# A change to a kernel

A Trainium2 kernel in raw Bass. Each change is traced through the code before it is run; then its result is given, and at the end why.

## The inputs

The reference program's inputs, by name, type and shape:

~~~text
L0_attn_hidden_states: float32 [16, 512, 128]
L0_attn_w_attn: float32 [384, 128]
L0_attn_b_attn: float32 [384]
L0_attn_w_proj: float32 [128, 128]
L0_attn_b_proj: float32 [128]
L0_ffn_Wg: float32 [128, 8]
L0_ffn_bg: float32 [8]
L0_ffn_W1: float32 [8, 128, 512]
L0_ffn_b1: float32 [8, 512]
L0_ffn_W2: float32 [8, 512, 128]
L0_ffn_b2: float32 [8, 128]
L1_attn_w_Q: float32 [128, 128]
L1_attn_w_K: float32 [128, 128]
L1_attn_w_V: float32 [128, 128]
L1_ffn_w_gate: float32 [352, 128]
L1_ffn_w_up: float32 [352, 128]
L1_ffn_w_down: float32 [128, 352]
~~~

## The kernel

This version passes the check below. Parts that the changes do not touch are left out, as marked.

~~~python
from contextlib import ExitStack
import concourse.bass as bass
from concourse import mybir
P = 128
F32 = mybir.dt.float32
BF16 = mybir.dt.bfloat16
U32 = mybir.dt.uint32
I32 = mybir.dt.int32
ALU = mybir.AluOpType
ACT = mybir.ActivationFunctionType
X_AXIS = mybir.AxisListType.X
S = 512
TT = S // P
E = 128
H = 16
D = E // H
G = 4
HG = H // G
VW = 32
PARTS = 3
MAXROW = 96
HALF = P // 2
SLAB = PARTS * D
MAX_ROWS = (MAXROW, 32)
# ... lines 25 to 31 left out
QUADS = G * TT
# ... lines 33 to 37 left out
    def sb(self, name, shape, dt=F32):
        return self.ctx.enter_context(self.nc.sbuf_tensor(name, shape, dt))
    def sem(self, name):
        return self.ctx.enter_context(self.nc.semaphore(name))
def stack_parts(sp, stacks, scratch, g, stacked):
    for which, stack in enumerate(stacks):
# ... lines 44 to 46 left out
            def copy(row, part, step, blocks):
                sp.dma_start(stack[row:row + blocks * D, slots:slots + 2, :].rearrange("p h t -> p (h t)"),
                             bass.AP(scratch.tensor, base + part * P * S, [[step * P * S, blocks], [H * S, D], [1, 2 * S]])
                             ).then_inc(stacked, 16)
# ... lines 51 to 65 left out
NE = 8
FC = 4
HID = 352
CHUNKS = [(c, min(P, HID - c)) for c in range(0, HID, P)]
BLOCK = 16
# ... lines 71 to 74 left out
class Quantiser:
    def __init__(self, nc, tmp, step, rows, nblocks):
        self.nc, self.step, self.rows, self.nblocks = nc, step, rows, nblocks
        self.amax, self.scale, self.over_scale, self.inv = (tmp["scales"][0:rows, k, 0:nblocks] for k in range(4))
        self.q, self.c = (tmp[name][0:rows, 0:nblocks * BLOCK] for name in ("quotient", "rounder"))
        self.tmp = tmp
    def blocks(self, a):
        return a.rearrange("p (b k) -> p b k", k=BLOCK)
    def over(self, per_block):
        return per_block.unsqueeze(2).broadcast_to([self.rows, self.nblocks, BLOCK])
    def largest(self, src, part=0, parts=1):
        n = self.nblocks // parts
        return self.nc.vector.tensor_reduce(self.amax[:, part * n:(part + 1) * n], src.rearrange("p (b k) -> p b k", k=BLOCK),
                                            X_AXIS, ALU.max, apply_absolute_value=True)
    def divisor(self, dve, base):
        dve.wait_ge(self.step, (base + 1))
        self.nc.vector.tensor_scalar(self.over_scale, self.amax, SIXTH_AND_MORE, 1e-12, ALU.mult, ALU.max
                                     ).then_inc(self.step, 1)
    def inverse(self, dve, base):
        dve.wait_ge(self.step, (base + 2))
        self.nc.vector.reciprocal(self.inv, self.over_scale).then_inc(self.step, 1)
    def quotient(self, dve, base, src):
        dve.wait_ge(self.step, (base + 3))
        self.nc.vector.tensor_tensor(self.blocks(self.q), self.blocks(src), self.over(self.inv), ALU.mult).then_inc(self.step, 1)
    def sizes(self, act, base, sized):
        act.wait_ge(self.step, (base + 4))
        self.nc.scalar.activation(self.c, self.q, ACT.Abs, scale=UP).then_inc(sized, 1)
    def sizes_by_bits(self, dve, base, sized, n):
        dve.wait_ge(self.step, (base + 4))
        self.nc.vector.tensor_scalar(self.c.bitcast(I32), self.q.bitcast(I32), 0x7FFFFFFF, None, ALU.bitwise_and).then_inc(sized, 1)
        dve.wait_ge(sized, 2 * n + 1)
        self.nc.vector.tensor_scalar(self.c, self.c, UP, None, ALU.mult).then_inc(sized, 1)
    def raised(self, dve, sized, n):
        dve.wait_ge(sized, n)
        self.nc.vector.scalar_tensor_tensor(self.q, self.c, LEAST, self.q, ALU.max, ALU.add).then_inc(self.step, 1)
    def lowered(self, dve, base, rounded):
        dve.wait_ge(self.step, (base + 5))
        self.nc.vector.scalar_tensor_tensor(self.q, self.c, LEAST, self.q, ALU.max, ALU.subtract).then_inc(rounded, 1)
    def scales(self, eng, base, scaled):
        eng.wait_ge(self.step, (base + 1))
        eng.tensor_scalar(self.scale, self.amax, -1.0 / 6.0, -1e-12, ALU.mult, ALU.min).then_inc(scaled, 1)
    def dequantised(self, eng, dst):
        return eng.tensor_tensor(self.blocks(dst), self.blocks(self.q), self.over(self.scale), ALU.mult)
# ... lines 118 to 125 left out
ST = STEP * TT
TILE = 256
LANES = 4
# ... lines 129 to 133 left out
class Uses:
    def __init__(self, NB, middle, end, ring_of, first, last, ahead, only, pairs):
        self.NB, self.ahead, self.only = NB, ahead, only
        self.at = {}
# ... lines 138 to 141 left out
        for s in range(first, last):
            for j in range(HG):
                if j == HG // 2:
                    if self.max_quad(s) is not None and pairs:
                        for pair in range(2):
                            use("s", ("max", self.max_quad(s), pair))
# ... lines 148 to 154 left out
                use(ring_of[key[0]], key)
    def max_quad(self, s):
        return s if 0 <= s < QUADS * self.NB else None
    def exp_quad(self, s):
# ... lines 159 to 167 stand in the diff
def routed_rows(NB):
    return NB * S + TILE
def expert_tiles(NB):
    most = 2 * NB * S // TILE + NE - 1
# ... lines 172 to 174 left out
def layer_zero(nc, m, psum, dram, NB):
    wqk, wv, x = m["wqk0"], m["wv0"], m["x"]
    ident, ident_bf = m["ident"], m["ident_bf"]
    s_banks, t_banks, pv_bank = psum[0:S_BANKS], psum[S_BANKS:S_BANKS + T_BANKS], psum[7]
    scratch = dram["scratch"]
    LN = 7
    F = 12
# ... lines 182 to 187 left out
    MIDDLE = [("rowmax", g, 4 * g + 6) for g in range(G)] + [("out", g, F + 4 * g + 6) for g in range(G)] + [
        ("xnT", 0, -18), ("attnT", 0, F + 20), ("x2T", 0, F + 29)]
    END = [("v", 0, -3), ("qk", 0, -14), ("qk", 1, -13), ("proj", 0, F + 21), ("gate", 0, F + 31), ("rank", 0, F + 36),
           ("count", 0, F + 39)]
    ACT_WORK = [("normalise2", 0, F + 26), ("normalise2", 1, F + 27), ("ratio", 0, F + 34)]
    DVE_WORK = [("clear_keys", 0, -25), ("key_rows", 0, -22), ("first_normalise", 0, -21), ("second_keys", 0, -20),
# ... lines 194 to 196 left out
    POOL_WORK = [("split_max", g, 4 * g + 4) for g in range(G)]
# ... lines 198 to 201 left out
    SP_WORK = [("max_out", g, 4 * g + 7) for g in range(G)] + [("parts", 0, -11), ("parts", 1, -9)]
# ... lines 203 to 212 left out
    FIRST, LAST = -30, QUADS * (NB - 1) + F + 40
    uses = Uses(NB, MIDDLE, END, RING, FIRST, LAST, F, ONLY, False)
    at, due = uses.at, uses.due
# ... lines 216 to 218 left out
    with ExitStack() as ctx:
        mem = Mem(nc, ctx)
        sb = lambda name, shape, dt=F32: mem.sb("l0_" + name, shape, dt)
        sem = lambda name: mem.sem("l0_" + name)
        q_stack, k_stack, v_aug = m["q_stack"], m["k_stack"], m["v_aug"]
        probs = sb("probs", [P, PSLOTS, S])
        stats, mean_var, rstd = sb("stats", [P, TT, 6]), sb("mean_var", [P, TT, 2]), sb("rstd", [P, 4, TT])
        xn, xnT = sb("xn", [P, TT, E]), sb("xnT", [P, S])
# ... lines 227 to 232 left out
        oT, recip, attn = sb("oT", [P, S]), sb("recip", [P, TT * HG]), sb("attn", [P, 2, TT, E])
# ... lines 234 to 239 left out
        gap, ratio, total, share = sb("gap", [P, ST]), sb("ratio", [P, ST]), sb("total", [P, ST]), sb("share", [P, ST, 2])
        selected, placed = sb("selected", [P, ST, 2, NE]), sb("placed", [P, ST, 2, NE])
        either, place = sb("either", [P, ST, NE], BF16), sb("place", [P, ST, NE])
        in_step, before = sb("in_step", [P, NE]), sb("before", [P, NE], BF16)
# ... lines 244 to 250 left out
        count, tiles, ends = sb("count", [P, NE]), sb("tiles", [P, NE]), sb("ends", [P, NE])
# ... lines 252 to 254 left out
        s_mm, s_read, t_mm, t_read = sem("s_mm"), sem("s_read"), sem("t_mm"), sem("t_read")
# ... lines 256 to 265 left out
        const, step, ratio_ready, slot_ready = sem("const"), sem("step"), sem("ratio_ready"), sem("slot_ready")
        scattered = [sem(f"scattered{i}") for i in range(4)]
        table, filled = sem("table"), sem("filled")
# ... lines 269 to 398 left out
                nc.gpsimd.tensor_tensor(r, var, m["minus_half"][:, 0:TT], ALU.pow).then_inc(step_, 1)
# ... lines 400 to 523 left out
            def t_bank(key):
                p = at[key]
                if p >= T_BANKS:
                    pe.wait_ge(t_read, p - T_BANKS + 1)
                return t_banks[p % T_BANKS]
# ... lines 529 to 1001 left out
def experts(nc, m, psum, dram, NB):
    ident = m["ident"]
# ... lines 1004 to 1010 left out
    with ExitStack() as ctx:
        mem = Mem(nc, ctx)
        sb = lambda name, shape, dt=F32: mem.sb("experts_" + name, shape, dt)
        sem = lambda name: mem.sem("experts_" + name)
# ... lines 1015 to 1021 left out
        fp4_tmp = {"scales": sb("fp4_scales", [P, 4, HID // BLOCK]), "quotient": sb("fp4_quotient", [P, HID]),
                   "rounder": sb("fp4_rounder", [P, HID])}
        loaded = [sem(f"loaded{k}") for k in range(LANES)]
        stored = [sem(f"stored{k}") for k in range(LANES)]
# ... lines 1026 to 1116 left out
        def _(dve):
# ... lines 1118 to 1140 left out
            def upper_constants(i):
                stack = (*m["k_stack"], *m["q_stack"])[i]
# ... lines 1143 to 1147 left out
            for j in range(-2, NJ):
# ... lines 1149 to 1153 left out
                if j >= 0:
                    e = dve.value_load(m["tile_expert"][0:1, j:j + 1], min_val=0, max_val=NE - 1)
                    dve.wait_ge(y_mm, j + 1)
                    if turn_of(j) is not None:
                        _, _, cols, rows_, dst = turns[turn_of(j)]
                        nc.vector.tensor_copy(dst, y_bank[j % 2][0:cols, TILE:TILE + rows_])
                    if j >= LANES:
                        dve.wait_ge(stored[j % LANES], 16 * (j // LANES))
                    nc.vector.tensor_tensor(y[j % LANES][:, :, :], y_bank[j % 2][:, 0:TILE].rearrange("p (s e) -> p s e", s=SUB),
                                            m["b2"][:, e, :].unsqueeze(1).broadcast_to([P, SUB, E]), ALU.add).then_inc(y_ready, 1)
# ... lines 1164 to 1167 left out
def layer_one(nc, m, psum, dram, NB, out):
    wqk, wv, x = m["wqk1"], m["wv1"], m["x"]
    ident, ident_bf = m["ident"], m["ident_bf"]
    s_pairs, t_banks, pv_bank = m["bank_pairs"], psum[4:4 + T_BANKS_1], psum[7]
    scratch = dram["scratch"]
    NC = len(CHUNKS)
# ... lines 1174 to 1196 stand in the diff
    with ExitStack() as ctx:
        mem = Mem(nc, ctx)
        sb = lambda name, shape, dt=F32: mem.sb("l1_" + name, shape, dt)
        sem = lambda name: mem.sem("l1_" + name)
        q_stack, k_stack, v_aug = m["q_stack"], m["k_stack"], m["v_aug"]
        probs = sb("probs", [P, PSLOTS, S])
        stats, mean_var, rstd = sb("stats", [P, TT, 6]), sb("mean_var", [P, TT, 2]), sb("rstd", [P, 4, TT])
        xn, xnT = sb("xn", [P, TT, E]), sb("xnT", [P, S])
# ... lines 1205 to 1210 left out
        oT, recip, attn = sb("oT", [P, S]), sb("recip", [P, TT * HG]), sb("attn", [P, 2, TT, E])
        slot_now, chosen_rows = sb("slot_now", [P, TT * 2], I32), sb("chosen_rows", [P, TT * 2, E])
        stats4, mean_var4, rstd4 = sb("stats4", [P, TT, 6]), sb("mean_var4", [P, TT, 2]), sb("rstd4", [P, 4, TT])
        xn4, xq, xqT = sb("xn4", [P, TT * E]), sb("xq", [P, TT * E]), sb("xqT", [P, S])
        h, hq, hqT = sb("h", [P, TT * HID]), sb("hq", [P, TT * HID]), sb("hqT", [P, NC, S])
        result = sb("result", [P, 2, S])
        x_scales, h_scales = sb("x_scales", [P, 4, S // BLOCK]), sb("h_scales", [P, 4, TT * HID // BLOCK])
        s_mm, s_read, t_mm, t_read = sem("s_mm"), sem("s_read"), sem("t_mm"), sem("t_read")
        stats_done, ln_step, xn_ready = sem("stats_done"), sem("ln_step"), sem("xn_ready")
        split_step, parts_out = sem("split_step"), sem("parts_out")
        stacked = [sem(f"stacked{g}") for g in range(G)]
        rowmax_step, max_rows = sem("rowmax_step"), sem("max_rows")
        pv_done, oT_ready, recip_done, x_done = sem("pv_done"), sem("oT_ready"), sem("recip_done"), sem("x_done")
        slot_copied, gathered, combined = sem("slot_copied"), sem("gathered"), sem("combined")
        stats4_done, ln4_step, xn4_ready = sem("stats4_done"), sem("ln4_step"), sem("xn4_ready")
        x_step, x_scaled, x_sized, x_rounded, x_quant = sem("x_step"), sem("x_scaled"), sem("x_sized"), sem("x_rounded"), sem("x_quant")
        h_step, h_scaled, h_sized, h_rounded, h_quant = sem("h_step"), sem("h_scaled"), sem("h_sized"), sem("h_rounded"), sem("h_quant")
# ... lines 1228 to 1233 stand in the diff
            return at[(kind, QUADS * b + TT * g + TT - 1, HG - 1 if kind == "exp" else 1)] + 1
        @block.sync
        def _(sp):
            def stack(b, g):
                sp.wait_ge(parts_out, 32 * (b + 1))
                if b >= 2:
                    sp.wait_ge(t_mm, group_end("exp", b - 2, g))
                stack_parts(sp, (q_stack[b % 2], k_stack[b % 2]), scratch, g, stacked[g])
            def parts(b, which):
# ... lines 1243 to 1245 left out
                dst = bass.AP(scratch.tensor, which * PARTS * P * S, [[S, P], [P * S, PARTS], [1, S]])
                sp.dma_start(dst, qk_parts[which][:, :, :]).then_inc(parts_out, 16)
            def max_out(b, g):
                sp.wait_ge(t_read, at[("rowmax", b, g)] + 1)
                stack_max(sp, q_stack[b % 2], rowmaxT, g, max_rows)
            def store(b):
# ... lines 1252 to 1257 stand in the diff
                        max_out(b, k)
                    if kind == "parts":
                        parts(b, k)
                    if kind == "stack":
# ... lines 1262 to 1269 stand in the diff
                if k == 0:
                    if b >= 1:
                        pool.wait_ge(gathered, 16 * 2 * TT * b)
                        pool.wait_ge(combined, 3 * b)
# ... lines 1274 to 1278 left out
            def combine(b, part):
                pair = chosen_rows[:, :, :].rearrange("p (t k) e -> p t k e", k=2)
# ... lines 1281 to 1284 left out
                else:
                    pool.wait_ge(combined, 3 * b + 1)
                    nc.gpsimd.tensor_tensor(pair[:, :, 0, :], pair[:, :, 0, :], pair[:, :, 1, :], ALU.add).then_inc(combined, 1)
                    pool.wait_ge(combined, 3 * b + 2)
                    xb = x[:, b, :].rearrange("p (t e) -> p t e", t=TT)
                    nc.gpsimd.tensor_tensor(xb, xb, pair[:, :, 0, :], ALU.add).then_inc(combined, 1)
# ... lines 1291 to 1299 left out
                nc.gpsimd.tensor_tensor(r, var, m["minus_half"][:, 0:TT], ALU.pow).then_inc(ln_step, 1)
# ... lines 1301 to 1317 left out
            def split(b, which):
# ... lines 1319 to 1330 left out
            def split_max(b, g):
                n = b * G + g
                src, parts, rest = rowmax[:, g % 2, :], rowmax_parts, rowmax_rest
# ... lines 1334 to 1345 left out
            def add_x(b):
# ... lines 1347 to 1349 left out
            def factors4(b):
# ... lines 1351 to 1357 left out
                nc.gpsimd.tensor_tensor(r, var, m["minus_half"][:, 0:TT], ALU.pow).then_inc(ln4_step, 1)
# ... lines 1359 to 1377 left out
            def add_down(b):
                pool.wait_ge(t_read, at[("down", b, 1)] + 1)
                nc.gpsimd.tensor_tensor(result[:, b % 2, :], result[:, b % 2, :], x[:, b, :], ALU.add).then_inc(added, 1)
            for s in slots:
                for kind, b, k in due(POOL_WORK, s):
# ... lines 1383 to 1398 left out
                    if kind == "xscales":
                        if b >= 1:
                            pool.wait_ge(x_quant, b)
                        xw.scales(pool, QUANT_STEPS * b, x_scaled)
                    if kind == "xq":
                        scaled_x(b)
                    if kind == "hscales":
                        if b >= 1:
                            pool.wait_ge(h_quant, b)
                        hw.scales(pool, QUANT_STEPS * b, h_scaled)
                    if kind == "hq":
# ... lines 1410 to 1415 stand in the diff
            def s_pair(key):
                p = at[key]
                if p >= S_PAIRS:
                    pe.wait_ge(s_read, p - S_PAIRS + 1)
                return s_pairs[p % S_PAIRS]
            def t_bank(key):
                p = at[key]
                if p >= T_BANKS_1:
                    pe.wait_ge(t_read, p - T_BANKS_1 + 1)
                return t_banks[p % T_BANKS_1]
            def scores_for_max(a, pair):
# ... lines 1427 to 1491 left out
            def gate(b, t):
# ... lines 1493 to 1495 left out
                nc.tensor.matmul(bank[:, 0:HID], xqT[:, t * P:(t + 1) * P], m["w_in_T"][:, 0, :],
                                 start=True, stop=True).then_inc(t_mm, 1)
            def up(b, k):
                pair = s_pair(("up", b, k))
                for i in range(2):
                    t = 2 * k + i
                    last = nc.tensor.matmul(pair[:, i * S:i * S + HID], xqT[:, t * P:(t + 1) * P], m["w_in_T"][:, 1, :],
                                            start=True, stop=True)
                last.then_inc(s_mm, 1)
            def turned_hq(b, k):
                c, r = CHUNKS[k]
                if k == 0:
                    pe.wait_ge(h_quant, b + 1)
                bank = t_bank(("turn", b, k))
                for t in range(TT):
                    last = nc.tensor.transpose(bank[0:r, t * P:(t + 1) * P], hq[:, t * HID + c:t * HID + c + r], ident[:, :])
                last.then_inc(t_mm, 1)
            def down(b, half):
                if half == 0:
                    pe.wait_ge(t_read, at[("turn", b, NC - 1)] + 1)
                bank = t_bank(("down", b, half))
                for i in range(TT // 2):
                    t = half * TT // 2 + i
                    for k, (c, r) in enumerate(CHUNKS):
# ... lines 1520 to 1525 stand in the diff
                    if j == HG // 2:
                        if a is not None:
                            for pair in range(2):
                                scores_for_max(a, pair)
                        for kind, b, k in due(MIDDLE, s):
                            if kind == "xnT":
                                turned_rows(b)
                            if kind == "rowmax":
                                turned_max(b, k)
                            if kind == "xqT":
# ... lines 1536 to 1541 stand in the diff
                    probs_v(uses.exp_quad(s - 1))
                for kind, b, k in due(END, s):
                    if kind == "out":
                        turned_out(b, k)
                    if kind == "qk":
                        project(b, k)
                    if kind == "v":
                        values(b)
                    if kind == "gate":
                        gate(b, k)
                    if kind == "up":
# ... lines 1553 to 1558 stand in the diff
                act.wait_ge(t_mm, at[key] + 1)
                return t_banks[at[key] % T_BANKS_1]
            def exp(a, j):
                bank = written(("exp", a, j))
                if a >= 2:
                    act.wait_ge(pv_done, a - 1)
                nc.scalar.activation(probs[:, (a * HG + j) % PSLOTS, :], bank[:, :], ACT.Exp, scale=SCALE).then_inc(t_read, 1)
            def read(kind, b, k):
                bank = written((kind, b, k))
                if kind == "xnT":
                    if b >= 1:
                        act.wait_ge(t_mm, at[("v", b - 1, 0)] + 1)
                        act.wait_ge(t_mm, at[("qk", b - 1, 1)] + 1)
                    nc.scalar.copy(xnT[:, :], bank[:, :]).then_inc(t_read, 1)
                if kind == "qk":
                    if b >= 1:
                        act.wait_ge(split_step, 8 * b - 4 + 4 * k)
                    nc.scalar.activation(qk_f[k][:, :], bank[:, :], ACT.Identity, bias=0.0).then_inc(t_read, 1)
                if kind == "v":
                    if b >= 2:
                        act.wait_ge(pv_done, QUADS * (b - 1))
                    nc.scalar.copy(v_aug[b % 2][:, :, :, 0:D], bank[:, :].rearrange("p (t h d) -> p t h d", t=TT, h=H)
                                   ).then_inc(t_read, 1)
                if kind == "rowmax":
                    if b > 0 or k > 0:
                        act.wait_ge(max_rows, 16 * MAX_DMAS * (b * G + k))
                    nc.scalar.copy(rowmaxT[:, :], bank[:, :].bitcast(BF16)[0:PARTS * HG * TT, 0:P]).then_inc(t_read, 1)
                if kind == "xqT":
                    if b >= 1:
                        act.wait_ge(s_mm, at[("up", b - 1, 1)] + 1)
                    nc.scalar.copy(xqT[:, :], bank[:, :]).then_inc(t_read, 1)
                if kind == "gate":
                    if b >= 1:
                        act.wait_ge(h_rounded, b)
                    nc.scalar.activation(h[:, k * HID:(k + 1) * HID], bank[:, 0:HID], ACT.Silu).then_inc(t_read, 1)
                if kind == "turn":
                    c, r = CHUNKS[k]
                    if b >= 1:
                        act.wait_ge(t_mm, at[("down", b - 1, 1)] + 1)
                    nc.scalar.copy(hqT[0:r, k, :], bank[0:r, :]).then_inc(t_read, 1)
                if kind == "down":
# ... lines 1600 to 1605 stand in the diff
                if n >= 1:
                    act.wait_ge(s_mm, at[("out", *divmod(n - 1, G))] + 1)
                nc.scalar.copy(oT[:, :], pv_bank[:, :]).then_inc(oT_ready, 1)
            def normalise4(b):
                act.wait_ge(ln4_step, LN * (b + 1))
                if b >= 1:
                    act.wait_ge(x_rounded, b)
                for t in range(TT):
# ... lines 1614 to 1619 stand in the diff
                        for kind, b, k in due(MIDDLE, s):
                            if RING[kind] == "t":
                                read(kind, b, k)
                    if j == 1 and uses.exp_quad(s - 2) is not None and uses.exp_quad(s - 2) % TT == TT - 1:
                        take_out(*divmod(uses.exp_quad(s - 2) // TT, G))
                    if uses.exp_quad(s) is not None:
                        exp(uses.exp_quad(s), j)
                for kind, b, k in due(END, s):
                    if RING[kind] == "t":
                        read(kind, b, k)
                for kind, b, k in due(ACT_WORK, s):
                    if kind == "normalise4":
                        normalise4(b)
                    if kind == "xsizes":
# ... lines 1634 to 1639 stand in the diff
                dve.wait_ge(s_mm, at[key] + 1)
                return s_pairs[at[key] % S_PAIRS]
            def take_max(a, pair):
                b, quad = divmod(a, QUADS)
                g, t = divmod(quad, TT)
                banks = written(("max", a, pair))
                if t == 0 and pair == 0 and b * G + g >= 2:
                    dve.wait_ge(rowmax_step, 4 * (b * G + g - 1))
                largest = rowmax[:, g % 2, :].rearrange("p (k i t) -> p i k t", k=2, t=TT)[:, pair, :, TT - 1 - t]
                nc.vector.tensor_reduce(largest, banks[:, :].rearrange("p (k n) -> p k n", k=2), X_AXIS, ALU.max).then_inc(s_read, 1)
            def read(kind, b, k):
                bank = written((kind, b, k))
                if kind == "out":
# ... lines 1653 to 1655 left out
                    if n >= 1:
                        dve.wait_ge(s_read, at[("out", *divmod(n - 1, G))] + 1)
                    nc.vector.reciprocal(r, o[:, :, :, D]).then_inc(recip_done, 1)
                    dve.wait_ge(recip_done, n + 1)
                    if k == 0 and b >= 2:
                        dve.wait_ge(x_done, b - 1)
                    dst = attn[:, b % 2, :, k * HG * D:(k + 1) * HG * D].rearrange("p t (j d) -> p t j d", j=HG)
                    nc.vector.tensor_tensor(dst, o[:, :, :, 0:D], r.unsqueeze(3).broadcast_to([P, TT, HG, D]),
                                            ALU.mult).then_inc(s_read, 1)
                if kind == "up":
                    tiles = h[:, 2 * k * HID:2 * (k + 1) * HID]
                    each = tiles.rearrange("p (t n) -> p t n", t=2)
                    dve.wait_ge(t_read, at[("gate", b, 2 * k + 1)] + 1)
                    nc.vector.tensor_tensor(each, each, bank[:, :].rearrange("p (t n) -> p t n", t=2)[:, :, 0:HID],
                                            ALU.mult).then_inc(s_read, 1)
                    dve.wait_ge(s_read, at[("up", b, k)] + 1)
                    if k == 0 and b >= 1:
                        dve.wait_ge(h_scaled, b)
# ... lines 1674 to 1679 stand in the diff
                    dve.wait_ge(done, 2 * b)
                dve.wait_ge(*ready)
                for t in range(TT):
                    last = nc.vector.bn_stats(into[:, t, :], x[:, b, t * E:(t + 1) * E])
                last.then_inc(done, 1)
                dve.wait_ge(done, 2 * b + 1)
# ... lines 1686 to 1691 stand in the diff
                        take_max(uses.max_quad(s), pair)
                for kind, b, k in due(END, s):
                    if RING[kind] == "s":
                        read(kind, b, k)
                for kind, b, k in due(DVE_WORK, s):
                    xb, hb = QUANT_STEPS * b, QUANT_STEPS * b
                    if kind == "stats":
                        statistics(b, stats_done, (combined, 3 * (b + 1)), stats, mean_var, (ln_step, LN * b))
                    if kind == "stats4":
                        statistics(b, stats4_done, (x_done, b + 1), stats4, mean_var4, (ln4_step, LN * b))
                    if kind == "xlargest":
# ... lines 1703 to 1705 left out
                        xw.largest(xn4[:, :]).then_inc(x_step, 1)
                        xw.divisor(dve, xb)
                    if kind == "xquotient":
                        xw.inverse(dve, xb)
                        if b >= 1:
                            dve.wait_ge(t_mm, at[("xqT", b - 1, 0)] + 1)
                        xw.quotient(dve, xb, xn4[:, :])
                    if kind == "xraised":
                        xw.raised(dve, x_sized, b + 1)
                    if kind == "xlowered":
                        xw.lowered(dve, xb, x_rounded)
                    if kind == "hinverse":
                        hw.divisor(dve, hb)
                        hw.inverse(dve, hb)
                    if kind == "hquotient":
                        if b >= 1:
                            dve.wait_ge(t_mm, at[("turn", b - 1, NC - 1)] + 1)
                        hw.quotient(dve, hb, h[:, :])
                    if kind == "hraised":
# ... lines 1725 to 1730 stand in the diff
        dram = dict(ins)
        dram["rows_in"] = nc.dram_tensor("rows_in", [NE * routed_rows(NB) + spare_tiles(NB) * TILE, E], F32, kind="Internal").ap()
        dram["rows_out"] = nc.dram_tensor("rows_out", [expert_tiles(NB), TILE, E], F32, kind="Internal").ap()
        dram["b1_by_expert"] = dram["b1"].rearrange("p (e c) -> p e c", e=NE)
        dram["scratch"] = nc.dram_tensor("scratch", [2, PARTS, P, S], BF16, kind="Internal").ap()
        m = {
            "x": mem.sb("x_res", [P, NB, S]),
            "ident": mem.sb("ident", [P, P]), "ident_bf": mem.sb("ident_bf", [P, P], BF16),
            "mask_rows_q": mem.sb("mask_rows_q", [P, S], BF16), "mask_rows_k": mem.sb("mask_rows_k", [P, P], BF16),
            "minus_half": mem.sb("minus_half", [P, 8]),
# ... lines 1741 to 1745 left out
            "w_in_T": mem.sb("w_in_T", [P, 2, HID]), "w_down_T": mem.sb("w_down_T", [P, len(CHUNKS), E]),
# ... lines 1747 to 1797 left out
~~~

## The check

Each version is built for the chip and then run in the instruction-level simulator with its race detector on. The run must end, and the outputs must be finite and agree with the reference within bounds. A version can fail by a data race, a semaphore race, a deadlock, NaN or inf, wrong values, a read of memory that it has not written, or a refusal by the build. The simulator fills memory that was never written with NaN and refuses most reads of bytes that still belong to an earlier tile. The race detector takes semaphore waits and drains, with what follows from them, as order. Queue order serves between TensorE's matmuls and transposes, except in the row-tile case below; on another engine it does not order a compute instruction's write after an earlier compute instruction's read, whatever the distance. It also counts as data races, when nothing orders them, two engines on one PSUM bank and 32-partition quadrant, reads included; two matmuls from different row tiles of one tiling mode into one bank and quadrant; and two Pool instructions in which different Q7 cores both read or both write the same 16 partitions, the cores being counted from each operand's start partition. A wait on an engine's compute instruction covers its earlier compute instructions. Most reads of SBUF or PSUM bytes last written under another tensor's name are refused, padding included.

## Change 1, to the kernel above

~~~diff
--- before.py
+++ after.py
@@ -159,9 +159,9 @@
         return self.max_quad(s - self.ahead)
     def due(self, table, s):
         found = []
-        for kind, k, offset in table:
+        for kind, k, offset, *batches in table:
             b, rest = divmod(s - offset, QUADS)
-            if rest == 0 and 0 <= b < self.NB and b in self.only.get(kind, (b,)):
+            if rest == 0 and 0 <= b < self.NB and b in self.only.get(kind, (b,)) and (not batches or b in batches[0]):
                 found.append((kind, b, k))
         return found
 ROUTE_STEPS = 13
@@ -1174,23 +1174,51 @@
     LN = 7
     F = AHEAD
     RING = {"xnT": "t", "qk": "t", "v": "t", "rowmax": "t", "out": "s",
-            "xqT": "t", "gate": "t", "up": "s", "turn": "t", "down": "t"}
+            "xqT": "t", "gate": "t", "up": "s", "turn": "t", "down": "t",
+            "last_xqT": "t", "last_gate": "t", "last_up": "s", "last_turn": "t", "last_down": "s"}
+    LAST_ONE, LATE = {NB - 1}, {NB - 2}
+    EARLY, NOT_LAST = set(range(NB - 2)), set(range(NB - 1))
     MIDDLE = [("rowmax", g, 4 * g + 6) for g in range(G)] + [
-        ("xnT", 0, -15), ("xqT", 0, F + 32)] + [("turn", k, F + 44) for k in range(NC)]
-    END = [("out", g, F + 4 * g + 6) for g in range(G)] + [("v", 0, 0), ("qk", 0, -9), ("qk", 1, -8)] + [("gate", t, F + 33) for t in range(2)] + [("up", 0, F + 33)] + [
-        ("gate", t, F + 33) for t in range(2, TT)] + [("up", 1, F + 33), ("down", 0, F + 45), ("down", 1, F + 53)]
-    ACT_WORK = [("normalise4", 0, F + 24), ("xsizes", 0, F + 27), ("hsizes", 0, F + 36)]
-    DVE_WORK = [("stats", 0, -20), ("stats4", 0, F + 22), ("xlargest", 0, F + 25), ("xquotient", 0, F + 26),
-                ("xraised", 0, F + 28), ("xlowered", 0, F + 29), ("hinverse", 0, F + 34), ("hquotient", 0, F + 35),
-                ("hraised", 0, F + 37), ("hlowered", 0, F + 38)]
+        ("xnT", 0, -15), ("xqT", 0, F + 32, EARLY), ("xqT", 0, F + 25, LATE)]
+    MIDDLE += [("turn", k, F + 44, EARLY) for k in range(NC)] + [("turn", k, F + 30, LATE) for k in range(NC)]
+    MIDDLE += [("last_xqT", i, F + 22 + i, LAST_ONE) for i in range(2)]
+    MIDDLE += [("last_turn", (i, k), F + 25 + 2 * i, LAST_ONE) for i in range(2) for k in range(NC)]
+    END = [("out", g, F + 4 * g + 6) for g in range(G)] + [("v", 0, 0), ("qk", 0, -9), ("qk", 1, -8)] + [
+        (kind, k, at_, batches) for at_, batches in ((F + 33, EARLY), (F + 25, LATE))
+        for kind, k in (("gate", 0), ("gate", 1), ("up", 0), ("gate", 2), ("gate", 3), ("up", 1))]
+    END += [("down", 0, F + 45, EARLY), ("down", 1, F + 53, EARLY), ("down", 0, F + 31, LATE), ("down", 1, F + 32, LATE)]
+    END += [(kind, k, F + 22 + i, LAST_ONE) for i in range(2)
+            for kind, k in (("last_gate", 2 * i), ("last_gate", 2 * i + 1), ("last_up", i))]
+    END += [("last_down", i, F + 26 + i, LAST_ONE) for i in range(2)]
+    ACT_WORK = [
+        ("normalise4", 0, F + 24, EARLY), ("xsizes", 0, F + 27, EARLY), ("hsizes", 0, F + 36, EARLY),
+        ("normalise4", 0, F + 21, LATE), ("xsizes", 0, F + 22, LATE), ("hsizes", 0, F + 26, LATE),
+        ("last_warm", 0, F + 17, LAST_ONE), ("last_normalise", 0, F + 20, LAST_ONE)]
+    ACT_WORK += [("last_xsizes", i, F + 20, LAST_ONE) for i in range(2)] + [("last_hsizes", i, F + 23 + i, LAST_ONE) for i in range(2)]
+    DVE_WORK = [("stats", 0, -20), ("stats4", 0, F + 22, EARLY), ("xlargest", 0, F + 25, EARLY),
+                ("xquotient", 0, F + 26, EARLY), ("xraised", 0, F + 28, EARLY), ("xlowered", 0, F + 29, EARLY),
+                ("hinverse", 0, F + 34, EARLY), ("hquotient", 0, F + 35, EARLY), ("hraised", 0, F + 37, EARLY),
+                ("hlowered", 0, F + 38, EARLY)]
+    DVE_WORK += [("stats4", 0, F + 20, LATE), ("xlargest", 0, F + 22, LATE), ("xquotient", 0, F + 22, LATE),
+                 ("xraised", 0, F + 23, LATE), ("xlowered", 0, F + 23, LATE), ("hinverse", 0, F + 26, LATE),
+                 ("hquotient", 0, F + 26, LATE), ("hraised", 0, F + 27, LATE), ("hlowered", 0, F + 27, LATE)]
+    DVE_WORK += [("last_add", 0, F + 19, LAST_ONE), ("stats4", 0, F + 19, LAST_ONE), ("last_normalise", 1, F + 20, LAST_ONE)]
+    DVE_WORK += [(kind, i, at_ + gap * i, LAST_ONE) for i in range(2)
+                 for kind, at_, gap in (("last_x", F + 20, 0), ("last_h", F + 22, 1))]
+    DVE_WORK += [("last_xq", i, F + 21, LAST_ONE) for i in range(2)] + [("last_hq", i, F + 24 + i, LAST_ONE) for i in range(2)]
     POOL_WORK = [("split_max", g, 4 * g + 5) for g in range(G)]
     POOL_WORK += [("gather", k, -30 + (0, 1, 3, 4)[k // 2]) for k in range(2 * TT)]
     POOL_WORK += [("combine", 0, -22), ("combine", 1, -21), ("factors", 0, -19), ("normalise", 0, -17),
-                  ("split", 0, -8), ("split", 1, -7), ("add_x", 0, F + 21), ("factors4", 0, F + 23),
-                  ("xscales", 0, F + 26), ("xq", 0, F + 30), ("hscales", 0, F + 34), ("hq", 0, F + 39), ("add_down", 0, F + 55)]
+                  ("split", 0, -8), ("split", 1, -7), ("add_x", 0, F + 21, EARLY), ("add_x", 0, F + 19, LATE),
+                  ("factors4", 0, F + 23, EARLY), ("factors4", 0, F + 21, LATE), ("factors4", 0, F + 20, LAST_ONE)]
+    POOL_WORK += [("xscales", 0, F + 26, EARLY), ("xq", 0, F + 30, EARLY), ("hscales", 0, F + 34, EARLY), ("hq", 0, F + 39, EARLY),
+                  ("add_down", 0, F + 55, EARLY)]
+    POOL_WORK += [("xscales", 0, F + 23, LATE), ("xq", 0, F + 24, LATE), ("hscales", 0, F + 26, LATE), ("hq", 0, F + 28, LATE),
+                  ("add_down", 0, F + 33, LATE), ("last_hq", 0, F + 25, LAST_ONE)]
     SP_WORK = [("max_out", g, 4 * g + 7) for g in range(G)] + [("parts", 0, -6), ("parts", 1, -5)]
-    SP_WORK += [("stack", g, (-4, -2, 1, 5)[g]) for g in range(G)] + [("store", 0, F + 56)]
-    FIRST, LAST = -30, QUADS * NB + F + 41
+    SP_WORK += [("stack", g, (-4, -2, 1, 5)[g]) for g in range(G)] + [("store", 0, F + 56, EARLY), ("store", 0, F + 34, LATE)]
+    SP_WORK += [("last_store", i, F + 28 + i, LAST_ONE) for i in range(2)]
+    FIRST, LAST = -30, QUADS * (NB - 1) + F + 41
     uses = Uses(NB, MIDDLE, END, RING, FIRST, LAST, F, {}, True)
     at, due = uses.at, uses.due
     slots = range(FIRST, LAST)
@@ -1228,6 +1256,18 @@
         added, stored = sem("added"), [sem("stored0"), sem("stored1")]
         xw = Quantiser(nc, {"scales": x_scales, "quotient": xq, "rounder": xn4}, x_step, P, S // BLOCK)
         hw = Quantiser(nc, {"scales": h_scales, "quotient": hq, "rounder": h}, h_step, P, TT * HID // BLOCK)
+        last_x_step, last_x_scaled, last_x_sized, last_x_rounded, last_x_quant = (
+            [sem(f"last_x_{n}{i}") for i in range(2)] for n in ("step", "scaled", "sized", "rounded", "quant"))
+        last_h_step, last_h_scaled, last_h_sized, last_h_rounded, last_h_quant = (
+            [sem(f"last_h_{n}{i}") for i in range(2)] for n in ("step", "scaled", "sized", "rounded", "quant"))
+        last_xn_ready, last_stored = [sem(f"last_xn_ready{i}") for i in range(2)], sem("last_stored")
+        warm = sb("warm", [P, 1])
+        half_of = lambda a, i: a[:, i * (a.shape[-1] // 2):(i + 1) * (a.shape[-1] // 2)]
+        nx, nh = S // BLOCK // 2, TT * HID // BLOCK // 2
+        last_xw = [Quantiser(nc, {"scales": x_scales[:, :, i * nx:(i + 1) * nx], "quotient": half_of(xq, i),
+                                  "rounder": half_of(xn4, i)}, last_x_step[i], P, nx) for i in range(2)]
+        last_hw = [Quantiser(nc, {"scales": h_scales[:, :, i * nh:(i + 1) * nh], "quotient": half_of(hq, i),
+                                  "rounder": half_of(h, i)}, last_h_step[i], P, nh) for i in range(2)]
         block = ctx.enter_context(nc.Block())
         of_batch = lambda a, b: a[:, b * 2 * TT:(b + 1) * 2 * TT]
         def group_end(kind, b, g):
@@ -1252,6 +1292,10 @@
                 sp.wait_ge(added, b + 1)
                 sp.dma_start(out[b].rearrange("(t p) e -> p t e", p=P),
                              result[:, b % 2, :].rearrange("p (t e) -> p t e", t=TT)).then_inc(stored[b % 2], 16)
+            def last_store(b, i):
+                sp.wait_ge(s_read, at[("last_down", b, i)] + 1)
+                sp.dma_start(out[b].rearrange("(t p) e -> p t e", p=P)[:, 2 * i:2 * i + 2, :],
+                             half_of(result[:, b % 2, :], i).rearrange("p (t e) -> p t e", t=2)).then_inc(last_stored, 16)
             for s in slots:
                 for kind, b, k in due(SP_WORK, s):
                     if kind == "max_out":
@@ -1262,8 +1306,11 @@
                         stack(b, k)
                     if kind == "store":
                         store(b)
-            for done in stored:
-                sp.wait_ge(done, 16 * NB // 2)
+                    if kind == "last_store":
+                        last_store(b, k)
+            for b in (NB - 2, NB - 3):
+                sp.wait_ge(stored[b % 2], 16 * (b // 2 + 1))
+            sp.wait_ge(last_stored, 32)
         @block.gpsimd
         def _(pool):
             def gather(b, k):
@@ -1410,6 +1457,10 @@
                         scaled_h(b)
                     if kind == "add_down":
                         add_down(b)
+                    if kind == "last_hq":
+                        pool.wait_ge(last_h_scaled[k], 1)
+                        pool.wait_ge(last_h_rounded[k], 1)
+                        last_hw[k].dequantised(pool, half_of(hq, k)).then_inc(last_h_quant[k], 1)
             pool.wait_ge(gathered, 16 * 2 * TT * NB)
         @block.tensor
         def _(pe):
@@ -1520,6 +1571,43 @@
                         last = nc.tensor.matmul(bank[:, i * P:(i + 1) * P], hqT[0:r, k, t * P:(t + 1) * P],
                                                 m["w_down_T"][0:r, k, :], start=k == 0, stop=k == NC - 1)
                 last.then_inc(t_mm, 1)
+            def last_turned_xq(b, i):
+                pe.wait_ge(last_x_quant[i], 1)
+                bank = t_bank(("last_xqT", b, i))
+                for t in range(2):
+                    last = nc.tensor.transpose(bank[:, t * P:(t + 1) * P], xq[:, (2 * i + t) * E:(2 * i + t + 1) * E], ident[:, :])
+                last.then_inc(t_mm, 1)
+            def last_gate(b, t):
+                if t % 2 == 0:
+                    pe.wait_ge(t_read, at[("last_xqT", b, t // 2)] + 1)
+                bank = t_bank(("last_gate", b, t))
+                nc.tensor.matmul(bank[:, 0:HID], xqT[:, t * P:(t + 1) * P], m["w_in_T"][:, 0, :],
+                                 start=True, stop=True).then_inc(t_mm, 1)
+            def last_up(b, i):
+                pair = s_pair(("last_up", b, i))
+                for j in range(2):
+                    t = 2 * i + j
+                    last = nc.tensor.matmul(pair[:, j * S:j * S + HID], xqT[:, t * P:(t + 1) * P], m["w_in_T"][:, 1, :],
+                                            start=True, stop=True)
+                last.then_inc(s_mm, 1)
+            def last_turned_hq(b, i, k):
+                c, r = CHUNKS[k]
+                if k == 0:
+                    pe.wait_ge(last_h_quant[i], 1)
+                bank = t_bank(("last_turn", b, (i, k)))
+                for j in range(2):
+                    t = 2 * i + j
+                    last = nc.tensor.transpose(bank[0:r, j * P:(j + 1) * P], hq[:, t * HID + c:t * HID + c + r], ident[:, :])
+                last.then_inc(t_mm, 1)
+            def last_down(b, i):
+                pe.wait_ge(t_read, at[("last_turn", b, (i, NC - 1))] + 1)
+                pair = s_pair(("last_down", b, i))
+                for j in range(2):
+                    t = 2 * i + j
+                    for k, (c, r) in enumerate(CHUNKS):
+                        last = nc.tensor.matmul(pair[:, j * P:(j + 1) * P], hqT[0:r, k, t * P:(t + 1) * P],
+                                                m["w_down_T"][0:r, k, :], start=k == 0, stop=k == NC - 1)
+                last.then_inc(s_mm, 1)
             for s in slots:
                 e, a = uses.exp_quad(s), uses.max_quad(s)
                 for j in range(HG):
@@ -1536,6 +1624,10 @@
                                 turned_xq(b)
                             if kind == "turn":
                                 turned_hq(b, k)
+                            if kind == "last_xqT":
+                                last_turned_xq(b, k)
+                            if kind == "last_turn":
+                                last_turned_hq(b, *k)
                     if e is not None:
                         scores_for_exp(e, j)
                 if uses.exp_quad(s - 1) is not None:
@@ -1553,6 +1645,12 @@
                         up(b, k)
                     if kind == "down":
                         down(b, k)
+                    if kind == "last_gate":
+                        last_gate(b, k)
+                    if kind == "last_up":
+                        last_up(b, k)
+                    if kind == "last_down":
+                        last_down(b, k)
         @block.scalar
         def _(act):
             def written(key):
@@ -1600,6 +1698,17 @@
                     if b >= 2:
                         act.wait_ge(stored[b % 2], 16 * (b // 2))
                     nc.scalar.copy(result[:, b % 2, k * S // 2:(k + 1) * S // 2], bank[:, 0:S // 2]).then_inc(t_read, 1)
+                if kind == "last_xqT":
+                    act.wait_ge(s_mm, at[("up", b - 1, 1)] + 1)
+                    nc.scalar.copy(xqT[:, 2 * k * P:(2 * k + 2) * P], bank[:, 0:2 * P]).then_inc(t_read, 1)
+                if kind == "last_gate":
+                    act.wait_ge(h_rounded, b)
+                    nc.scalar.activation(h[:, k * HID:(k + 1) * HID], bank[:, 0:HID], ACT.Silu).then_inc(t_read, 1)
+                if kind == "last_turn":
+                    i, chunk = k
+                    c, r = CHUNKS[chunk]
+                    act.wait_ge(t_mm, at[("down", b - 1, 1)] + 1)
+                    nc.scalar.copy(hqT[0:r, chunk, 2 * i * P:(2 * i + 2) * P], bank[0:r, 0:2 * P]).then_inc(t_read, 1)
             def take_out(b, g):
                 act.wait_ge(pv_done, QUADS * b + (g + 1) * TT)
                 n = b * G + g
@@ -1614,6 +1723,13 @@
                     last = nc.scalar.activation(xn4[:, t * E:(t + 1) * E], x[:, b, t * E:(t + 1) * E], ACT.Identity,
                                                 bias=rstd4[:, 3, t:t + 1], scale=rstd4[:, 1, t:t + 1])
                 last.then_inc(xn4_ready, 1)
+            def last_normalise(b):
+                act.wait_ge(ln4_step, LN * (b + 1))
+                act.wait_ge(x_rounded, b)
+                for t in range(2):
+                    last = nc.scalar.activation(xn4[:, t * E:(t + 1) * E], x[:, b, t * E:(t + 1) * E], ACT.Identity,
+                                                bias=rstd4[:, 3, t:t + 1], scale=rstd4[:, 1, t:t + 1])
+                last.then_inc(last_xn_ready[0], 1)
             for s in slots:
                 for j in range(HG):
                     if j == HG // 2:
@@ -1634,6 +1750,14 @@
                         xw.sizes(act, QUANT_STEPS * b, x_sized)
                     if kind == "hsizes":
                         hw.sizes(act, QUANT_STEPS * b, h_sized)
+                    if kind == "last_warm":
+                        nc.scalar.activation(warm[:, :], m["minus_half"][:, 0:1], ACT.Silu)
+                    if kind == "last_normalise":
+                        last_normalise(b)
+                    if kind == "last_xsizes":
+                        last_xw[k].sizes(act, 0, last_x_sized[k])
+                    if kind == "last_hsizes":
+                        last_hw[k].sizes(act, 0, last_h_sized[k])
         @block.vector
         def _(dve):
             def written(key):
@@ -1674,6 +1798,19 @@
                     last = hw.largest(tiles, k, 2)
                     if k == 1:
                         last.then_inc(h_step, 1)
+                if kind == "last_up":
+                    tiles = half_of(h, k)
+                    each = tiles.rearrange("p (t n) -> p t n", t=2)
+                    dve.wait_ge(t_read, at[("last_gate", b, 2 * k + 1)] + 1)
+                    nc.vector.tensor_tensor(each, each, bank[:, :].rearrange("p (t n) -> p t n", t=2)[:, :, 0:HID],
+                                            ALU.mult).then_inc(s_read, 1)
+                    dve.wait_ge(s_read, at[("last_up", b, k)] + 1)
+                    dve.wait_ge(h_scaled, b)
+                    last_hw[k].largest(tiles).then_inc(last_h_step[k], 1)
+                if kind == "last_down":
+                    dve.wait_ge(stored[b % 2], 16 * (b // 2))
+                    dst = half_of(result[:, b % 2, :], k)
+                    nc.vector.tensor_tensor(dst, bank[:, 0:2 * P], half_of(x[:, b, :], k), ALU.add).then_inc(s_read, 1)
             def statistics(b, done, ready, into, mean_var_, factors_used):
                 if b >= 1:
                     dve.wait_ge(*factors_used)
@@ -1686,6 +1823,50 @@
                 for t in range(TT):
                     last = nc.vector.bn_aggr(mean_var_[:, t, :], into[:, t, :])
                 last.then_inc(done, 1)
+            def last_add(b):
+                dve.wait_ge(s_read, at[("out", b, G - 1)] + 1)
+                nc.vector.tensor_tensor(x[:, b, :], x[:, b, :], attn[:, b % 2, :, :].rearrange("p t e -> p (t e)"),
+                                        ALU.add).then_inc(x_done, 1)
+            def last_normalise(b):
+                dve.wait_ge(ln4_step, LN * (b + 1))
+                dve.wait_ge(x_rounded, b)
+                for t in range(2, TT):
+                    last = nc.vector.tensor_scalar(xn4[:, t * E:(t + 1) * E], x[:, b, t * E:(t + 1) * E],
+                                                   rstd4[:, 1, t:t + 1], rstd4[:, 3, t:t + 1], ALU.mult, ALU.add)
+                last.then_inc(last_xn_ready[1], 1)
+            def last_x(b, i):
+                w, src = last_xw[i], half_of(xn4, i)
+                dve.wait_ge(last_xn_ready[i], 1)
+                dve.wait_ge(x_quant, b)
+                w.largest(src).then_inc(last_x_step[i], 1)
+                w.divisor(dve, 0)
+                w.scales(dve, 0, last_x_scaled[i])
+                w.inverse(dve, 0)
+                dve.wait_ge(t_mm, at[("xqT", b - 1, 0)] + 1)
+                w.quotient(dve, 0, src)
+            def last_xq(b, i):
+                w = last_xw[i]
+                w.raised(dve, last_x_sized[i], 1)
+                w.lowered(dve, 0, last_x_rounded[i])
+                dve.wait_ge(last_x_scaled[i], 1)
+                dve.wait_ge(last_x_rounded[i], 1)
+                w.dequantised(dve, half_of(xq, i)).then_inc(last_x_quant[i], 1)
+            def last_h(b, i):
+                w, src = last_hw[i], half_of(h, i)
+                w.divisor(dve, 0)
+                dve.wait_ge(h_quant, b)
+                w.scales(dve, 0, last_h_scaled[i])
+                w.inverse(dve, 0)
+                dve.wait_ge(t_mm, at[("turn", b - 1, NC - 1)] + 1)
+                w.quotient(dve, 0, src)
+            def last_hq(b, i):
+                w = last_hw[i]
+                w.raised(dve, last_h_sized[i], 1)
+                w.lowered(dve, 0, last_h_rounded[i])
+                if i == 1:
+                    dve.wait_ge(last_h_scaled[i], 1)
+                    dve.wait_ge(last_h_rounded[i], 1)
+                    w.dequantised(dve, half_of(hq, i)).then_inc(last_h_quant[i], 1)
             for s in slots:
                 if uses.max_quad(s) is not None:
                     for pair in range(2):
@@ -1725,6 +1906,18 @@
                         hw.raised(dve, h_sized, b + 1)
                     if kind == "hlowered":
                         hw.lowered(dve, hb, h_rounded)
+                    if kind == "last_add":
+                        last_add(b)
+                    if kind == "last_normalise":
+                        last_normalise(b)
+                    if kind == "last_x":
+                        last_x(b, k)
+                    if kind == "last_xq":
+                        last_xq(b, k)
+                    if kind == "last_h":
+                        last_h(b, k)
+                    if kind == "last_hq":
+                        last_hq(b, k)
 def build(nc, ins, out, NB):
     with ExitStack() as ctx:
         mem = Mem(nc, ctx)
~~~

### Trace

Step 1. Inventory, in diff order.
- `due`: optional fourth table field filters batches.
- Layer-one tables: the same kinds get different offsets for `EARLY = set(range(NB - 2))` and `LATE = {NB - 2}`. New `last_*` kinds serve `LAST_ONE`. `LAST` drops by 16 slots.
- Semaphores: two per half for step, scaled, sized, rounded, quant; plus `last_xn_ready`, `last_stored`; one tile `warm`; half-width Quantisers over x_scales, h_scales, xq, hq, xn4, h.
- SP: `last_store`, new final waits. Pool: `last_hq`.
- PE: `last_turned_xq`, `last_gate`, `last_up`, `last_turned_hq`, `last_down` (s pair).
- ACT: three reads, `last_normalise`, sizes, warm.
- DVE: `last_up`, `last_down`, `last_add`, `last_normalise`, `last_x`, `last_xq`, `last_h`, `last_hq`.

Step 2. Does the filter cope with both table forms? `for kind, k, offset, *batches in table` gives `batches == []` for three fields and a one-set list for four. `b in batches[0]` is legal. Keys such as `("last_turn", b, (i, k))` hash, and ACT unpacks `i, chunk = k`. `RING` holds all new PSUM kinds. This is sound.

Step 3. Does every slot lie in range? `LAST = QUADS * (NB - 1) + F + 41`. Let R(n) mean slot 16(NB-1)+F+n, since `QUADS = G * TT` = 16. Batch NB-1 at offset F+n is R(n); NB-2 is R(n-16); NB-3 is R(n-32). Latest last-batch work is `last_store` at R(29). The store of NB-3 is F+56, so R(24). The store of NB-2 is F+34, so R(18). All fit below R(41). But the NB-2 store now precedes the NB-3 store in SP order, which calls for a look at every crossing of the two batches.

Step 4. Half Quantiser counts. Largest gives step 1, divisor 2, inverse 3, quotient 4, and raised 5. `lowered` waits for base+5 with base 0. `sizes` waits 4. Each half has its own semaphores. `scales(dve, ...)` waits for 1 and uses `eng.tensor_scalar`, legal on the vector engine. In `last_xq`, scaled and rounded are both waited for before `dequantised`. The counts agree.

Step 5. Half buffers against batch NB-2. `last_x` waits `x_quant, b` before `largest`, and `at[("xqT", b - 1, 0)] + 1` before rewriting xq. `last_gate` waits `h_rounded, b` before h, and `last_up` waits `h_scaled, b` before amax. `last_h` waits `h_quant, b` before scale. hqT halves wait for `("down", b - 1, 1)`. Each old reader is named by a wait.

Step 6. `x_done` changes writer from Pool to DVE in the last batch. Could the two increments swap? DVE ran `stats4` for NB-2 with `(x_done, b + 1)`, the value NB-1, before `last_add`; so the last increment comes after Pool's. `last_add` waits for the group-3 `out` and its `attn` reads follow. No race here.

Step 7. Crossing of NB-3 and NB-2 in the x half. NB-3: xqT at R(0), gate at R(1). NB-2: `xquotient` F+22 is R(6), xqT F+25 is R(9). `dve.wait_ge(t_mm, at[("xqT", b - 1, 0)] + 1)` refers to R(0). This is earlier, so it can be met.

Step 8. Same question for the h half. NB-3 is EARLY whenever NB is at least 3: hquotient F+35 is R(3), hlowered R(6), hq R(7), and `("turn", k, F + 44, EARLY)` is R(12). NB-2 is LATE: gate/up F+25 is R(9), `("hquotient", 0, F + 26, LATE)` is R(10), `("hsizes", 0, F + 26, LATE)` is R(10), turn F+30 is R(14).
The DVE code for hquotient says `dve.wait_ge(t_mm, at[("turn", b - 1, NC - 1)] + 1)`. With b = NB-2, DVE at R(10) waits for a PE transpose issued at R(12). Before the change the corresponding slots were F+44 and F+51, the right way round.
A wait on a later slot is harmless only if PE can get there without anything that stands behind the wait. Can it?

Step 9. ACT at the end of slot R(10) runs `hw.sizes(act, QUANT_STEPS * b, h_sized)`, whose `act.wait_ge(self.step, (base + 4))` needs the quotient, the fourth step of batch NB-2. The quotient stands behind the DVE wait. So ACT stops in R(10) and performs no exp of R(11).
PE in R(11): exp quad s-F is 16(NB-1)+11, a real quad of the last batch, so four `scores_for_exp` use the t ring. `t_banks = psum[4:4 + T_BANKS_1]` with `pv_bank = psum[7]` leaves at most three banks if they do not overlap. The fourth score needs `pe.wait_ge(t_read, p - T_BANKS_1 + 1)`, hence ACT's exp of R(11). ACT incremented nothing beyond R(10). The body of `scores_for_exp` is left out, but the ring contract of `t_bank` is printed. PE halts at j = 3 of R(11), before `turned_hq` at j = `HG // 2` of R(12).
Cycle: DVE waits for PE's turn, ACT waits for DVE's quotient, PE waits for ACT's t_read.

Step 10. Is there a second, independent cycle that does not rest on the bank count? `("down", 1, F + 53, EARLY)` for NB-3 is R(21). LATE turn is R(14) and LATE down 0 is R(15). ACT's read of turn for NB-2 has `act.wait_ge(t_mm, at[("down", b - 1, 1)] + 1)`, i.e. R(21). PE's `down(NB-2, 0)` at R(15) first does `pe.wait_ge(t_read, at[("turn", b, NC - 1)] + 1)`. That read is behind ACT's wait, and PE cannot reach R(21) past R(15). This closes the loop with only in-order queues, so a deadlock is certain even if the first cycle were avoided.

Step 11. Does it depend on NB? With NB = 2, EARLY is empty, b-1 for LATE is -1, and neither wait is issued as `b >= 1` fails. NB's value is not printed. The final `for b in (NB - 2, NB - 3)` wait and the many `b >= 2` guards indicate at least three batches, and with those the cycles stand.

Step 12. Remaining: `last_down` adds PSUM pair and x into result on DVE, one PSUM input, legal; its `stored` wait names the store two batches back at R(24), ahead of `last_store` at R(28). `warm` is written and never read; its source `minus_half` is older constant data. Final SP waits total 32 on `last_stored`, two DMAs of 16.

Step 13. Weighing: the last-batch path traces clean, while the compressed NB-2 schedule overtakes NB-3's unmoved turn and second down. The circular wait is met on every schedule once NB is at least 3. The forecast is a deadlock; the doubt left is an NB of 2.

Verdict before the run: it deadlocks (chance of passing: 14 in 100).

### Result

The version deadlocked.

~~~text
DeadlockException: Deadlock detected!
simulate(): machine quiescent with 26 timeline(s) still parked — deadlock:
  Core 0: DVE waits for PE, PE waits for ACT, ACT waits for DVE.
  Core 0: DVE is stuck at I-44217 (EventSemaphore, just before kernel.py:98): l1_t_mm (Sem173) is 1275 and must be >= 1281. PE I-37423 (Matmult, kernel.py:1496) would add 1, but PE is stuck at it; 38 more instructions would add to it.
  Core 0: PE is stuck at I-37423 (Matmult, kernel.py:1496): l1_t_read (Sem174) is 1272 and must be >= 1273. ACT I-41765 (Activation, kernel.
~~~

## Trying a fix

Step 9 found it. DVE's count 1281 is `("turn", NB - 3, NC - 1)` at R(12), needed at R(10); PE, with 1275 t tiles done, lacks one ACT release: 1272 of 1273. ACT's line is cut. Step 10's late down and the add and store behind it move too.

~~~diff
--- before.py
+++ after.py
@@ -1181,5 +1181,5 @@
     MIDDLE = [("rowmax", g, 4 * g + 6) for g in range(G)] + [
         ("xnT", 0, -15), ("xqT", 0, F + 32, EARLY), ("xqT", 0, F + 25, LATE)]
-    MIDDLE += [("turn", k, F + 44, EARLY) for k in range(NC)] + [("turn", k, F + 30, LATE) for k in range(NC)]
+    MIDDLE += [("turn", k, F + 41, EARLY) for k in range(NC)] + [("turn", k, F + 30, LATE) for k in range(NC)]
     MIDDLE += [("last_xqT", i, F + 22 + i, LAST_ONE) for i in range(2)]
     MIDDLE += [("last_turn", (i, k), F + 25 + 2 * i, LAST_ONE) for i in range(2) for k in range(NC)]
@@ -1187,5 +1187,5 @@
         (kind, k, at_, batches) for at_, batches in ((F + 33, EARLY), (F + 25, LATE))
         for kind, k in (("gate", 0), ("gate", 1), ("up", 0), ("gate", 2), ("gate", 3), ("up", 1))]
-    END += [("down", 0, F + 45, EARLY), ("down", 1, F + 53, EARLY), ("down", 0, F + 31, LATE), ("down", 1, F + 32, LATE)]
+    END += [("down", 0, F + 42, EARLY), ("down", 1, F + 43, EARLY), ("down", 0, F + 31, LATE), ("down", 1, F + 32, LATE)]
     END += [(kind, k, F + 22 + i, LAST_ONE) for i in range(2)
             for kind, k in (("last_gate", 2 * i), ("last_gate", 2 * i + 1), ("last_up", i))]
@@ -1213,9 +1213,9 @@
                   ("factors4", 0, F + 23, EARLY), ("factors4", 0, F + 21, LATE), ("factors4", 0, F + 20, LAST_ONE)]
     POOL_WORK += [("xscales", 0, F + 26, EARLY), ("xq", 0, F + 30, EARLY), ("hscales", 0, F + 34, EARLY), ("hq", 0, F + 39, EARLY),
-                  ("add_down", 0, F + 55, EARLY)]
+                  ("add_down", 0, F + 45, EARLY)]
     POOL_WORK += [("xscales", 0, F + 23, LATE), ("xq", 0, F + 24, LATE), ("hscales", 0, F + 26, LATE), ("hq", 0, F + 28, LATE),
                   ("add_down", 0, F + 33, LATE), ("last_hq", 0, F + 25, LAST_ONE)]
     SP_WORK = [("max_out", g, 4 * g + 7) for g in range(G)] + [("parts", 0, -6), ("parts", 1, -5)]
-    SP_WORK += [("stack", g, (-4, -2, 1, 5)[g]) for g in range(G)] + [("store", 0, F + 56, EARLY), ("store", 0, F + 34, LATE)]
+    SP_WORK += [("stack", g, (-4, -2, 1, 5)[g]) for g in range(G)] + [("store", 0, F + 46, EARLY), ("store", 0, F + 34, LATE)]
     SP_WORK += [("last_store", i, F + 28 + i, LAST_ONE) for i in range(2)]
     FIRST, LAST = -30, QUADS * (NB - 1) + F + 41
~~~

Batch NB-3 now turns at R(9), runs its downs at R(10) and R(11), adds at R(13) and stores at R(14), each before the R(10), R(14), R(17) and R(18) of batch NB-2 that rest on it. Its hq at R(7) still precedes the turn. Ring positions follow the tables, so counts stay consistent. The risks are a left-out wait that meets the moved slots and a second fault in the last batch's path, which the deadlock kept from running. Chance of passing: 82 in 100.

The patched version passed the check.

The pass confirms that the four moved table lines together remove the deadlock; it was not run on a chip. The patch cures by slot order and adds no wait. It also moves every earlier batch, and the second down now comes one slot after the first instead of eight. "that rest on it" is too wide: NB-2's `add_down` does not wait for NB-3's. The adds' and stores' moves are not proven by a run of their own.

## Why change 1 failed

Each engine's stream runs in order, so no wait may depend on work behind a wait that it blocks. The rule comes from the code. In the starting kernel the turn stood at F+44 and the next batch's quotient at F+51; the second down stood at F+53 and the next turn at F+60. A chip would hang too, since no increment can arrive (not run).

The trace in hindsight. The forecast of a deadlock was right. Steps 8 and 9 decided it, and both hold.

Step 9 rested on the left-out body of `scores_for_exp` and on "at most three banks"; the counts imply three. Step 11 inferred NB from guards; the deadlock on this wait, issued only under `b >= 1`, supports at least three.

Step 10's second cycle (turn read at R(14) waiting for `("down", 1, F + 53, EARLY)` at R(21)) was not reached in the failing run. The patched version does not have it: `("down", 1, F + 43, EARLY)` is R(11) for batch NB-3.

To carry over. When one batch's stages are moved earlier in a software-pipelined slot table, convert the previous batch's unmoved stages to the same absolute slots. Where a cross-batch wait then names a stage in a later slot, check that the other engine can reach that stage without anything that stands behind the wait, by way of a third engine too.
